# A change to a kernel

A Trainium2 kernel in raw Bass. Each change is traced through the code before it is run; then its result is given, and at the end why.

## The inputs

From the reference program:

~~~python
kernel_name = 'mk_prb_d4_jaxref_r8_775e81'
~~~

The reference program's inputs, by name, type and shape:

~~~text
L0_attn_inputs: float32 [16, 256, 128]
L0_attn_W_in: float32 [128, 512]
L0_attn_K_conv: float32 [4, 1, 256]
L0_attn_b_conv: float32 [256]
L0_attn_W_x: float32 [128, 96]
L0_attn_W_dt: float32 [64, 256]
L0_attn_b_dt: float32 [256]
L0_attn_A_log: float32 [256, 16]
L0_attn_D: float32 [256]
L0_attn_W_out: float32 [256, 128]
L0_attn_b_out: float32 [128]
L0_ffn_norm_weight: float32 [128]
L0_ffn_router_weight: float32 [16, 128]
L0_ffn_router_bias: float32 [16]
L0_ffn_fc1_weight: float32 [12, 512, 128]
L0_ffn_fc1_bias: float32 [12, 512]
L0_ffn_fc2_weight: float32 [12, 128, 512]
L0_ffn_fc2_bias: float32 [12, 128]
L0_ffn_constant_vectors: float32 [2, 128]
L1_attn_Wq: float32 [128, 128]
L1_attn_bq: float32 [128]
L1_attn_Wk: float32 [128, 128]
L1_attn_bk: float32 [128]
L1_attn_Wv: float32 [128, 128]
L1_attn_bv: float32 [128]
L1_attn_Wo: float32 [128, 128]
L1_attn_bo: float32 [128]
L1_ffn_w1: float32 [8, 352, 128]
L1_ffn_w2: float32 [8, 128, 352]
L1_ffn_w3: float32 [8, 352, 128]
L1_ffn_new_w1: float32 [1, 352, 128]
L1_ffn_new_w2: float32 [1, 128, 352]
L1_ffn_new_w3: float32 [1, 352, 128]
L1_ffn_gate_weight: float32 [8, 128]
L1_ffn_new_gate_weight: float32 [1, 128]
L1_ffn_gate_bias: float32 [1]
L2_attn_w_qkv: float32 [128, 384]
L2_attn_b_qkv: float32 [384]
L2_attn_a_q: float32 [8, 16]
L2_attn_b_q: float32 [16, 8]
L2_attn_a_v: float32 [8, 16]
L2_attn_b_v: float32 [16, 8]
L2_attn_w_proj: float32 [128, 128]
L2_attn_b_proj: float32 [128]
L2_ffn_ln_g: float32 [128]
L2_ffn_ln_b: float32 [128]
L2_ffn_attn_w: float32 [128, 128]
L2_ffn_attn_b: float32 [128]
L2_ffn_gate_w: float32 [128, 8]
L2_ffn_w1: float32 [8, 128, 512]
L2_ffn_b1: float32 [8, 512]
L2_ffn_w2: float32 [8, 512, 128]
L2_ffn_b2: float32 [8, 128]
L2_ffn_next_w: float32 [128, 128]
L2_ffn_next_b: float32 [128]
L3_attn_ln_g: float32 [128]
L3_attn_ln_b: float32 [128]
L3_attn_W_in: float32 [128, 640]
L3_attn_b_in: float32 [640]
L3_attn_W_out: float32 [256, 128]
L3_attn_b_out: float32 [128]
L3_attn_gamma_q: float32 [128]
L3_attn_beta_q: float32 [128]
L3_attn_gamma_k: float32 [128]
L3_attn_beta_k: float32 [128]
L3_ffn_wg: float32 [128, 8]
L3_ffn_w1: float32 [8, 128, 512]
L3_ffn_b1: float32 [8, 512]
L3_ffn_w2: float32 [8, 512, 128]
L3_ffn_b2: float32 [8, 128]
~~~

## The kernel

This version passes the check below. Parts that the changes do not touch are left out, as marked.

~~~python
from collections import namedtuple
from contextlib import ExitStack, contextmanager
import concourse.bass as bass
from concourse import mybir
F32 = mybir.dt.float32
BF16 = mybir.dt.bfloat16
I32 = mybir.dt.int32
ALU = mybir.AluOpType
ACT = mybir.ActivationFunctionType
AX_X = mybir.AxisListType.X
P = 128
D = 128
BATCH, T = 16, 256
N = BATCH * T
NT = N // P
QT = T // P
HEADS = 16
HD = D // HEADS
# ... lines 19 to 22 left out
DI, DS, DTR, TAPS = 256, 16, 64, 4
DC = DI // P
E0, CAP0, F0, FIRST_MLP0 = 16, 512, 512, 4
E1, H1 = 9, 352
H1_CUTS = [(0, 128), (128, 128), (256, 96)]
TILES1 = (2 * N + E1 * (P - 1)) // P
E2, F2 = 8, 512
EG = 256
E3, CAP3, F3 = 8, 640, 512
FC = F0 // P
class Names:
    pass
class Chain:
    def __init__(self, eng, sem, base=0):
        self.eng, self.sem, self.base, self.n = eng, sem, base, 0
# ... lines 38 to 46 left out
def section(nc, title, *names):
    sems = [nc.alloc_semaphore(f"{title}_{n}") for n in names]
    with ExitStack() as ctx:
        def sb(name, shape, dt=F32):
            return ctx.enter_context(nc.sbuf_tensor(f"{title}_{name}", shape, dt))
        yield namedtuple("Section", names + ("sems", "sb"))(*sems, sems, sb)
    nc.clear_and_free_semaphores(sems)
    nc.all_engine_barrier()
def rows(ap):
    return ap.rearrange("p a b -> p (a b)")
def setup(nc, g, t, x_in):
    with section(nc, "setup", "filled", "consts") as s, nc.Block() as block:
        @block.sync
        def _(sp):
            n = NT // len(x_in)
            for i, arrived in enumerate(x_in):
                sp.dma_start(g.x[:, i * n:(i + 1) * n, :],
                             t["x"].rearrange("(t p) d -> p t d", p=P)[:, i * n:(i + 1) * n, :]).then_inc(arrived, 16)
        @block.gpsimd
        def _(pool):
            for b, v in ((g.ident, 0.0), (g.ident_b, 0.0), (g.ones_b, 1.0), (g.before, 0.0),
                         (g.ones_row, 1.0), (g.zeros, 0.0)):
                nc.gpsimd.memset(b[:], v).then_inc(s.filled, 1)
            pool.wait_ge(s.filled, 6)
            for b in (g.ident, g.ident_b):
                nc.gpsimd.affine_select(out=b[:], in_=b[:], compare_op=ALU.not_equal, fill=1.0, base=0,
                                        pattern=[[-1, P]], channel_multiplier=1).then_inc(s.consts, 1)
            nc.gpsimd.affine_select(out=g.before[:], in_=g.before[:], compare_op=ALU.is_ge, fill=1.0, base=0,
                                    pattern=[[-1, P]], channel_multiplier=1).then_inc(s.consts, 1)
            pool.wait_ge(s.consts, 3)
def normalise(nc, g, title, src, dst, dst_t, scale_col=None, bias_col=None, pool_job=None,
# ... lines 78 to 80 left out
    with section(nc, title, "cols_in", "stats_done", "aggr_done", "var_ready", "std_ready", "rstd_step", "xn_ready",
                 "turned", "t_ready", "job_done", "router_in", "router_scaled", "zeroed", "logits_done", "row_in", "r2_step",
                 "r2_sqrt", "xr_ready") as s:
        W = s.sb("router", [P, max(n_exp, 1)])
# ... lines 85 to 97 left out
        with nc.Block() as block:
            @block.sync
            def _(sp):
# ... lines 101 to 119 left out
            def _(pool):
                if pool_job:
                    pool_job(pool, s.job_done)
            @block.vector
            def _(dve):
# ... lines 125 to 160 left out
            def _(pe):
# ... lines 162 to 186 left out
            def _(act):
                act.wait_ge(s.var_ready, 1)
                nc.scalar.activation(std[:], rstd[:], ACT.Sqrt).then_inc(s.std_ready, 1)
                if second:
                    act.wait_ge(s.r2_step, 3)
                    nc.scalar.activation(std2[:], var2[:], ACT.Sqrt).then_inc(s.r2_sqrt, 1)
                if n_cols:
                    act.wait_ge(s.cols_in, n_cols)
                for b in range(NT // G):
                    act.wait_ge(s.turned, b + 1)
                    to = dst_t[:, b * G * P:(b + 1) * G * P]
                    if scale_col is not None:
                        nc.scalar.activation(to, g.ps[:, b % LB, :], ACT.Identity, scale=cols[:, 0:1],
                                             bias=cols[:, 1:2]).then_inc(s.t_ready, 1)
                    else:
                        nc.scalar.copy(to, g.ps[:, b % LB, :]).then_inc(s.t_ready, 1)
                act.wait_ge(s.t_ready, NT // G)
# ... lines 204 to 215 left out
    c.step(v.tensor_tensor(var[:], var[:], inv[:], ALU.mult))
    c.step(v.tensor_scalar(var[:], var[:], -0.5, 1.5, ALU.mult, ALU.add))
    c.step(v.tensor_tensor(r2[:], var[:], inv[:], ALU.mult))
# ... lines 219 to 231 stand in the diff
    CH = 512
    NCH = N // CH
    KBC = 3 * 2 * DS
    W = 2 * DS
    FROM, BESIDE = 6, 5
    NEAR = (E0 - FIRST_MLP0) * CAP0
    with section(nc, "front", *ROUTE, "w_in", "xz_ready", "gate_ready", "gate_out0", "gate_out1", "act_done", "biased",
                 "b_out_in", "near_in", "delta_in", "dt_ready", "dtx_done", "z_ready", "zb_done", "high_done", "rem_done",
# ... lines 240 to 248 left out
        rem = s.sb("rem", [KBC, 2, CH])
        with ExitStack() as early:
            job = routing(nc, g, s, lambda name, shape, dt=F32: early.enter_context(
                nc.sbuf_tensor(f"route0_{name}", shape, dt)), t, "route0", E0, 2, CAP0, FIRST_MLP0, r, banks=(4, 5),
# ... lines 253 to 265 left out
        with nc.Block() as block:
            @block.sync
            def _(sp):
                sp.dma_start(bc[:], t["m_b_conv"]).then_inc(s.w_in, 16)
# ... lines 270 to 287 left out
            def _(pool):
                job.gpsimd(pool)
                pool.wait_ge(s.r_placed, 1)
                def pace(i):
                    if i < 12:
                        pool.wait_ge(s.xz_ready, AT_SCATTER + i // 2)
                scatter(nc, pool, scattered, g.xn, disp, r, 2, pace=pace)
            @block.tensor
            def _(pe):
# ... lines 297 to 346 left out
            def _(act):
                def high(ch):
                    act.wait_ge(s.dt_ready, ch + 1)
                    nc.scalar.copy(bc3[:, cols(ch)], g.ps[0:KBC, bc_bank(ch), :]).then_inc(s.high_done, 1)
# ... lines 351 to 406 left out
            def _(dve):
                def take(ch):
                    dve.wait_ge(s.dt_ready, ch + 1)
                    if ch >= 2:
                        dve.wait_ge(s.z_ready, ch - 1)
                        dve.wait_ge(s.split_done, ch - 1)
                    nc.vector.tensor_copy(dtx[:, ch % 2], g.ps[:, dt_bank(ch), :]).then_inc(s.dtx_done, 1)
                    dve.wait_ge(s.high_done, ch + 1)
                    nc.vector.tensor_tensor(rem[:, ch % 2], g.ps[0:KBC, bc_bank(ch), :], bc3[:, cols(ch)],
                                            ALU.subtract).then_inc(s.rem_done, 1)
                def give(ch):
# ... lines 418 to 423 left out
                    low = bc3[2 * W:3 * W, cols(ch)]
# ... lines 425 to 456 left out
def mamba_scan(nc, g, t, u, gate_d, delta, bc3, sel, disp, ybuf, r, scattered, f):
# ... lines 458 to 472 left out
    with section(nc, "scan", *names, "skip_made", "skip_used", "zeroed", "du_ready", "b_ready", "b_copied", "bu_made",
# ... lines 474 to 493 left out
        gate_in, ew_in, ex_in = (s.gate_in0, s.gate_in1), (s.ew_in0, s.ew_in1), (s.ex_in0, s.ex_in1)
# ... lines 495 to 503 left out
        with nc.Block() as block:
# ... lines 505 to 744 left out
            def _(dve):
# ... lines 746 to 799 left out
def scatter(nc, pool, done, src, disp, r, top, tiles=range(NT), pace=lambda i: None):
# ... lines 801 to 808 left out
def routing(nc, g, s, sb, t, title, n_exp, top, cap, first, r, banks=(1, 2), scale=None):
    E, K = n_exp, top
    LB, (POS, TOT) = 7, banks
    biased = title in ("route0", "route1")
    bias = sb("bias", [P, E])
# ... lines 814 to 844 left out
    def sync(sp):
        if title == "route0":
            sp.dma_start(bias[:], t["f0_router_b"].to_broadcast([P, E])).then_inc(s.r_in, 16)
        if title == "route1":
            sp.dma_start(bias[:], t["f1_gate_b"].to_broadcast([P, E])).then_inc(s.r_in, 16)
    def tensor(pe):
        pe.wait_ge(s.r_chosen, 1)
        ch = chosen[:].rearrange("p t e -> p (t e)")
        nc.tensor.matmul(g.ps[:, POS, 0:NT * E], g.before[:], ch, start=True, stop=True)
        nc.tensor.matmul(g.ps[:, TOT, 0:NT * E], g.ones_b[:], ch, start=True, stop=True).then_inc(s.r_pos, 1)
    def scalar(act):
        act.wait_ge(s.r_shift, 1)
        if title == "route0":
            nc.scalar.activation(val[:, 0, :], sm[:], ACT.Tanh, scale=0.5)
            nc.scalar.activation(val[:, 1, :], sm[:], ACT.Tanh, scale=-0.5).then_inc(s.r_exp, 1)
        else:
            nc.scalar.activation(p[:], lg[:], ACT.Sigmoid if title == "route1" else ACT.Exp
                                 ).then_inc(s.r_exp, 1)
    def vector(dve):
# ... lines 864 to 935 left out
        else:
# ... lines 937 to 948 left out
            dve.sem_inc(s.r_placed, 1)
# ... lines 950 to 968 left out
            else:
# ... lines 970 to 973 left out
                c.step(v.tensor_tensor(r.w[:], val[:], sm[:, None, :].to_broadcast([P, K, NT]), ALU.mult))
        dve.sem_inc(s.r_done, 1)
# ... lines 976 to 980 left out
        nc.gpsimd.iota(token[:], pattern=[[P, NT]], base=0, channel_multiplier=1,
                       allow_small_or_imprecise_dtypes=True).then_inc(s.r_iota, 1)
# ... lines 983 to 989 stand in the diff
        with nc.Block() as block:
# ... lines 991 to 996 stand in the diff
                    mix.tensor(pe)
                job.tensor(pe)
            @block.scalar
            def _(act):
                job.scalar(act)
            @block.vector
            def _(dve):
                if mix:
                    mix.first(dve)
                job.vector(dve)
                if mix:
                    mix.last(dve)
# ... lines 1009 to 1018 stand in the diff
    h = sb("h", [P, 2, H1])
    ht = sb("ht", [P, 2, len(H1_CUTS), P])
    yo = sb("yo", [P, 2, D])
    x_in, stored = (s.x_in0, s.x_in1), (s.stored0, s.stored1)
    def each(eng, body):
        body(0, 0, 0, 0, 2)
        body(1, 0, 1, 1, 2)
        with eng.Fori(1, NJ // 2 - 1) as it:
            for p in range(2):
# ... lines 1028 to 1036 stand in the diff
            sp.wait_ge(s.turned, j + 1)
            sp.dma_start(xin[:, p, :], disp[bass.ds(j * P, P), :]).then_inc(x_in[p], 16)
# ... lines 1039 to 1045 stand in the diff
            pe.wait_ge(x_in[p], (turn + 1) * 16)
            pe.wait_ge(s.y_out, j - 1)
            nc.tensor.transpose(g.ps[:, 4 * p, 0:P], xin[:, p, :], g.ident[:]).then_inc(s.turned, 1)
        def up(j, p):
            e = tile_expert(j)
            pe.wait_ge(s.xt_ready, j + 1)
            pe.wait_ge(s.h_ready, j + 1)
            for m in range(2):
                ins = nc.tensor.matmul(g.ps[:, 4 * p + 1 + m, 0:H1], xt[:, p, :],
                                       rows(w13[:, bass.ds(e, 1), m * H1:(m + 1) * H1]), start=True, stop=True)
            ins.then_inc(s.ab_ready, 1)
        def down(j, p):
            e = tile_expert(j)
            pe.wait_ge(s.ht_ready, j + 3)
# ... lines 1060 to 1065 left out
        def body(j, it, p, before, after):
# ... lines 1067 to 1070 left out
            pe.wait_ge(s.h_ready, j + 3)
            pe.wait_ge(s.ht_ready, j + 1)
# ... lines 1073 to 1075 left out
            ins.then_inc(s.ht_turned, 1)
# ... lines 1077 to 1079 left out
        nc.tensor.transpose(g.ps[:, 0, 0:P], xin[:, 0, :], g.ident[:]).then_inc(s.turned, 1)
        pe.wait_ge(x_in[1], 16)
        nc.tensor.transpose(g.ps[:, 4, 0:P], xin[:, 1, :], g.ident[:]).then_inc(s.turned, 1)
# ... lines 1083 to 1086 left out
    def scalar(act):
# ... lines 1088 to 1093 left out
        def body(j, it, p, before, after):
# ... lines 1095 to 1101 left out
            nc.scalar.copy(ht[0:n, p, 2, :], g.ps[0:n, 4 * p + 3, 2 * P:3 * P]).then_inc(s.ht_ready, 1)
        silu(0, 0)
        each(act, body)
    def vector(dve):
        dve.sem_inc(s.y_out, 2)
        dve.sem_inc(s.h_ready, 2)
        def take(j, p):
            dve.wait_ge(s.turned, j + 3)
            nc.vector.tensor_copy(xt[:, p, :], g.ps[:, 4 * p, 0:P]).then_inc(s.xt_ready, 1)
        def gated(j, p, reader):
            dve.wait_ge(s.a_ready, j + 1)
            if reader:
                dve.wait_ge(s.ht_turned, j - 1)
            nc.vector.tensor_tensor(h[:, p, :], g.ps[:, 4 * p + 2, 0:H1], a[:, p, :],
                                    ALU.mult).then_inc(s.h_ready, 1)
        def give(j, turn, p):
            dve.wait_ge(s.y_ready, j + 1)
            if not isinstance(turn, int) or turn:
                dve.wait_ge(stored[p], turn * 16)
            nc.vector.tensor_copy(yo[:, p, :], g.ps[:, 4 * p, P:2 * P]).then_inc(s.y_out, 1)
        def body(j, it, p, before, after):
            if before >= 2:
                give(j - 2, it - 1, p)
            if after >= 2:
                take(j + 2, p)
            if after >= 1:
                gated(j + 1, 1 - p, before >= 1)
        take(0, 0)
        take(1, 1)
# ... lines 1131 to 1134 left out
    def gpsimd(pool):
        def body(j, it, p, before, after):
            pool.wait_ge(s.y_out, j + 3)
            pool.dma_start(ybuf[bass.ds(j * P, P), :], yo[:, p, :]).then_inc(stored[p], 16)
        each(pool, body)
# ... lines 1140 to 1146 stand in the diff
        r = Names()
        r.rows_i = c.enter_context(nc.sbuf_tensor("rows1", [P, 2, NT], I32))
        r.scat_i = c.enter_context(nc.sbuf_tensor("places1", [P, 2, NT], I32))
        r.w = c.enter_context(nc.sbuf_tensor("w1", [P, 2, NT], F32))
        r.tile_e = c.enter_context(nc.sbuf_tensor("tile_e", [1, TILES1], I32))
        disp = nc.dram_tensor("disp1", (TILES1 * P, D), F32, kind="Internal").ap()
# ... lines 1153 to 1170 stand in the diff
        r.rows_i = c.enter_context(nc.sbuf_tensor("rows3", [P, 1, NT], I32))
        r.scat_i = c.enter_context(nc.sbuf_tensor("places3", [P, 1, NT], I32))
        r.w = c.enter_context(nc.sbuf_tensor("w3", [P, 1, NT], F32))
        disp = nc.dram_tensor("disp3", (E3 * CAP3, D), F32, kind="Internal").ap()
        ybuf = nc.dram_tensor("ybuf3", (E3 * CAP3, D), F32, kind="Internal").ap()
        normalise(nc, g, "norm3", g.x, g.xn, g.xn_t, router=t["f3_gate"], n_exp=E3, disp=disp)
        route(nc, g, t, "route3", E3, 1, CAP3, 0, r)
        gated_and_experts(nc, g, t, out, disp, ybuf, r)
def gated_and_experts(nc, g, t, out, disp, ybuf, r):
# ... lines 1180 to 1192 left out
    with section(nc, "gau", *names, "w_in", "rows_in", "r2_step", "r2_sqrt", "xs_ready", "turned", "xt_ready",
# ... lines 1194 to 1200 left out
        bv = s.sb("bv", [P, EG])
# ... lines 1202 to 1228 left out
        ex_in, ew_in, stored = (s.ex_in0, s.ex_in1), (s.ew_in0, s.ew_in1), (s.stored0, s.stored1)
# ... lines 1230 to 1237 left out
        with nc.Block() as block:
            @block.sync
            def _(sp):
# ... lines 1241 to 1277 left out
            def _(pool):
                for i in range(NT):
                    if i >= AHEAD:
                        pool.wait_ge(s.paced, i - AHEAD + 1)
                    pool.indirect_dma_start(disp, bass.IndirectOffsetOnAxis(ap=r.scat_i[:, 0, i:i + 1], axis=0),
                                            g.xn[:, i, :], None, bounds_check=disp.shape[0] - 1,
                                            oob_is_err=False).then_inc(s.scattered, 16)
                for p in range(2):
                    pool.wait_ge(stored[p], NC // 2 * 16)
                for i in range(NT):
                    pool.wait_ge(s.paced, min(Q_GATHER + i + 1, STEPS))
                    pool.indirect_dma_start(gb[:, i, :], None, ybuf,
                                            bass.IndirectOffsetOnAxis(ap=r.rows_i[:, 0, i:i + 1], axis=0),
                                            bounds_check=ybuf.shape[0] - 1,
                                            oob_is_err=False).then_inc(gathered[i // GRP], 16)
            @block.tensor
            def _(pe):
                pe.wait_ge(s.w_in, 144)
                def turn(b):
# ... lines 1297 to 1420 left out
            def _(act):
# ... lines 1422 to 1436 left out
                def take_turned(b):
# ... lines 1438 to 1442 left out
                    nc.scalar.activation(xt[:, b % 4], g.ps[:, Z_BANK, 0:T], ACT.Identity, scale=ln_g[:],
                                         bias=ln_b[:]).then_inc(s.xt_ready, 1)
                def silu_uz(b):
# ... lines 1446 to 1454 left out
                    for c in range(EC):
                        ins = nc.scalar.activation(ut[:, b % 2, c, :], g.ps[:, U_BANK, c * T:(c + 1) * T], ACT.Silu,
                                                   bias=bu[:, c:c + 1])
# ... lines 1458 to 1465 left out
                def hidden(c, half):
# ... lines 1467 to 1471 left out
                    for f in (2 * half, 2 * half + 1):
                        act.wait_ge(s.h_ready, 4 * c + f + 1)
                        nc.scalar.activation(eht[:, c % 2, f, 0:n * P], g.ps[:, H_BANK + f % 2, 0:n * P], ACT.Relu,
                                             bias=ew[:, e % 2, B1 + f:B1 + f + 1]).then_inc(s.act_done, 1)
# ... lines 1476 to 1497 left out
            def _(dve):
# ... lines 1499 to 1544 left out
                def take_tokens(c):
# ... lines 1546 to 1549 left out
                    if c >= 2:
                        dve.wait_ge(s.h_ready, 4 * (c - 1))
                    vv.tensor_copy(ext[:, c % 2, 0:n * P], g.ps[:, TY_BANK, 0:n * P]).then_inc(s.ext_ready, 1)
                def take_result(c):
# ... lines 1554 to 1557 left out
                    if c >= 2:
                        dve.wait_ge(stored[c % 2], c // 2 * 16)
# ... lines 1560 to 1584 left out
                    take_result(c - 1)
                    for n in combined_at(step):
                        combine(n)
# ... lines 1588 to 1670 stand in the diff
    NP = BATCH * PAIRS
    NG = HEADS // 4
    LEAD = 12
# ... lines 1674 to 1677 left out
    W = 3 * P if causal else 2 * T
# ... lines 1679 to 1682 left out
    FILLS = 4
    MID = 4 * PAIRS
    GRP = 4
# ... lines 1686 to 1697 stand in the diff
        wv_s = s.sb("wv", [P, D])
        wo_s = s.sb("wo", [P, D])
        bv_s = s.sb("bv", [P, D])
        bo_s = s.sb("bo", [P, D])
# ... lines 1702 to 1704 left out
        mb = s.sb("mb", [P, 2, PAIRS, 2 * (3 if causal else 2)])
        if causal:
# ... lines 1707 to 1709 left out
        qk_in = (s.qk_in0, s.qk_in1, s.qk_in2, s.qk_in3)
        mx_in = (s.mx_in0, s.mx_in1)
        gathered = s.sems[:NGRP]
        def weights(sp):
            for dst, src in ((wv_s, wv), (wo_s, wo), (bv_s, bv), (bo_s, bo)):
                sp.dma_start(dst[:], src).then_inc(s.w_in, 16)
# ... lines 1716 to 1726 left out
        def early_load(sp, b, half):
            sp.wait_ge(s.filled, FILLS)
            load_half(sp, b, half)
        def fill_beside(dve):
            nc.vector.memset(ks[:, 2:4], -1.0).then_inc(s.filled, 1)
            nc.vector.memset(mb[:], 0.0).then_inc(s.filled, 1)
        def fill(pool):
            nc.gpsimd.memset(ks[:, 0:2], -1.0).then_inc(s.filled, 1)
            nc.gpsimd.memset(vx[:], 0.0).then_inc(s.filled, 1)
            n_consts = 0
            if causal:
                for c in (half_eye, ahead_k, ahead_q):
                    nc.gpsimd.memset(c[:], 0.0).then_inc(s.consts, 1)
                n_consts += 3
                pool.wait_ge(s.consts, 3)
                for at in (0, HR):
                    for h in range(2):
                        e, k, q = (c[at:at + HR, h, :] for c in (half_eye, ahead_k, ahead_q))
                        nc.gpsimd.affine_select(out=e, in_=e, compare_op=ALU.not_equal, fill=1.0, base=h * HR,
                                                pattern=[[-1, P]], channel_multiplier=1).then_inc(s.consts, 1)
                        nc.gpsimd.affine_select(out=k, in_=k, compare_op=ALU.is_ge, fill=-1e30, base=h * HR,
                                                pattern=[[-1, P]], channel_multiplier=1).then_inc(s.consts, 1)
                        nc.gpsimd.affine_select(out=q, in_=q, compare_op=ALU.is_ge, fill=-1e30, base=-h * HR,
                                                pattern=[[1, P]], channel_multiplier=-1).then_inc(s.consts, 1)
                        n_consts += 3
                pool.wait_ge(s.consts, n_consts)
            pool.wait_ge(s.filled, FILLS)
            nc.gpsimd.memset(vx[:, :, :, :, HD:HD + 1], 1.0).then_inc(s.ones_set, 1)
# ... lines 1755 to 1765 stand in the diff
        pr = s.sb("pr", [P, RING, 2, W])
        ot = s.sb("ot", [P, 2, NG, T])
        rc = s.sb("rc", [P, 2, HEADS])
        on = s.sb("on", [P, QT, D])
        on_t = s.sb("on_t", [P, T])
        if moe:
            gb = s.sb("gb", [P, NT, D])
            gathered_rows = (g.xn, gb)
            job = moe(s, s.sb)
        if dense:
            job = dense(s, s.sb)
        def fetch_step(n):
            return MID + 1 + n * 3 // 2
        def due_sums(step):
            if not moe:
# ... lines 1781 to 1786 left out
        def last_sums():
            return range(sum(len(due_sums(step)) for step in steps), 2 * NT) if moe else []
# ... lines 1789 to 1793 left out
        with nc.Block() as block:
            @block.sync
            def _(sp):
                def load(b):
                    for half in range(2):
                        load_half(sp, b, half)
                def top(b):
                    sp.wait_ge(s.mt_ready, b + 1)
                    for half in range(2):
# ... lines 1803 to 1814 stand in the diff
                        load(b + BUFS)
                    if (moe or dense) and (b + 1) * PAIRS == MID:
# ... lines 1817 to 1822 stand in the diff
                    scatter(nc, pool, r.scattered, g.xn, disp, r, 2, range(cut, NT),
                            lambda i: pool.wait_ge(s.m_ready, (i - cut) * 7 // 4 + 1))
                    job.gpsimd(pool)
                    for n in range(2 * NT):
                        i, k = divmod(n, 2)
                        pool.wait_ge(s.s_ready, fetch_step(n))
                        pool.indirect_dma_start(gathered_rows[k][:, i, :], None, ybuf,
                                                bass.IndirectOffsetOnAxis(ap=r.rows_i[:, k, i:i + 1], axis=0),
                                                bounds_check=ybuf.shape[0] - 1,
# ... lines 1832 to 1837 stand in the diff
                    if j == 0:
                        pe.wait_ge(qk_in[p], (b // BUFS + 1) * LOADS)
                    if step >= 1:
# ... lines 1841 to 1843 left out
                    for q in range(QT):
                        lo, hi = ((0, P), (P, 3 * P))[q] if causal else (q * T, (q + 1) * T)
                        for half in range(2):
                            rows_of = slice(half * HR, half * HR + KR)
                            ins = nc.tensor.matmul(g.ps[:, 2 * m_slot(i) + half, lo:hi],
                                                   qs[rows_of, p, j, q * P:(q + 1) * P], ks[rows_of, p, j, 0:hi - lo],
                                                   start=True, stop=not causal)
                        if causal:
# ... lines 1852 to 1964 left out
                    if b >= 1 and j == OUT:
                        project_out(b - 1)
            @block.scalar
# ... lines 1968 to 1973 stand in the diff
                    if i >= RING:
                        act.wait_ge(s.pv_done, i // 2 - 1)
                    at = 2 * s_slot(i)
                    nc.scalar.activation(pr[:, i % RING], g.ps[:, at:at + 2, 0:W], ACT.Exp,
                                         scale=scale).then_inc(s.p_ready, 1)
                def take_outputs(gi):
                    act.wait_ge(s.pv_done, gi + 1)
                    nc.scalar.copy(ot[:, gi // NG % 2, gi % NG, :], g.ps[:, O_BANK, 0:T]).then_inc(s.o_taken, 1)
                for step in steps:
# ... lines 1983 to 1985 left out
                    if (moe or dense) and step == MID:
                        job.scalar(act)
# ... lines 1988 to 1990 left out
                    if b >= 1 and j == BACK:
                        act.wait_ge(s.back_turned, b)
                        nc.scalar.copy(on_t[:], g.ps[:, MISC, 0:T]).then_inc(s.back_done, 1)
                    if 0 <= b + 1 < BATCH and j == TURN:
# ... lines 1995 to 1997 left out
                        nc.scalar.copy(mt[:, (b + 1) % 2, :], g.ps[0:4 * PAIRS, MISC, 0:T]).then_inc(s.mt_ready, 1)
            @block.vector
            def _(dve):
# ... lines 2001 to 2006 stand in the diff
                    at = 2 * m_slot(i)
                    if causal:
# ... lines 2009 to 2015 left out
                def split_maximum(b):
                    c = Chain(dve, s.m_step, b * (3 if causal else 1))
# ... lines 2018 to 2026 left out
                    v.tensor_tensor(m2[:, :, :, 1, :], found.rearrange("p j g n -> p n g j"), m2[:, :, :, 0, :],
                                    ALU.subtract).then_inc(s.nm_ready, 1)
                def normal(b, q):
# ... lines 2030 to 2033 left out
                    v.reciprocal(rc[:, q, :], o[:, :, HD]).then_inc(s.r_step, 1)
                    dve.wait_ge(s.r_step, 2 * b + q + 1)
                    v.tensor_tensor(on[:, q, :].rearrange("p (h d) -> p h d", d=HD), o[:, :, 0:HD],
                                    rc[:, q, :, None].to_broadcast([P, HEADS, HD]), ALU.mult).then_inc(s.n_done, 1)
# ... lines 2038 to 2045 left out
                for step in steps:
# ... lines 2047 to 2049 left out
                    if (moe or dense) and step == MID:
                        dve.wait_ge(s.out_done, MID // PAIRS - 1)
                        job.vector(dve)
# ... lines 2053 to 2058 left out
                    if 0 <= b + 1 < BATCH and j == VALUES:
                        dve.wait_ge(s.v_ready, b + 2)
                        v.tensor_tensor(vx[:, (b + 1) % 2, :, :, 0:HD],
                                        g.ps[:, MISC, 0:QT * D].rearrange("p (k h d) -> p k h d", k=QT, h=HEADS),
                                        bv_s[:, None, :].to_broadcast([P, QT, D]).rearrange(
# ... lines 2064 to 2069 stand in the diff
                            dve.wait_ge(s.f_added, E2)
                        xs = g.x[:, (b - 1) * QT:b * QT, :]
                        v.tensor_tensor(xs, xs, g.ps[:, MISC, 0:QT * D].rearrange("p (k d) -> p k d", k=QT),
# ... lines 2073 to 2081 left out
def lora_buffers(sb):
    k = Names()
# ... lines 2084 to 2095 left out
def lora_mix(nc, g, s, sb, k, in_done, out):
    LORA_SCALE = 2.0
    Q, V, QW, VW, B_BANK = 0, 3, 4, 6, 5
    a, bb, eye, w, bi = k.a, k.bb, k.eye, k.w, k.bi
    mix = sb("mix", [P, 2, P])
    products, weights = (Q, V), (QW, VW)
    def tensor(pe):
        for i in range(2):
            pe.wait_ge(in_done[i], 80)
            for c in range(2):
                ins = nc.tensor.matmul(g.ps[:, products[i], 0:P], a[:, i, c, :], bb[:, i, c, :], start=(c == 0),
                                       stop=(c == 1))
            ins.then_inc(s.m_product, 1)
        for i in range(2):
            pe.wait_ge(s.m_mixed, i + 1)
            nc.tensor.matmul(g.ps[:, weights[i], 0:P], w[:, i, :], mix[:, i, :], start=True, stop=True)
            if i == 0:
                ins = nc.tensor.matmul(g.ps[:, B_BANK, 0:1], mix[:, 0, :], bi[:, 0:1], start=True, stop=True)
            else:
                ins = nc.tensor.matmul(g.ps[:, B_BANK, P:2 * P], bi[:, 1:2].to_broadcast([P, P]), mix[:, 1, :],
                                       start=True, stop=True)
            ins.then_inc(s.m_both, 1)
    def first(dve):
# ... lines 2119 to 2122 left out
    def last(dve):
        dve.wait_ge(s.m_both, 2)
        nc.vector.tensor_copy(out.wq[:], g.ps[:, QW, 0:P]).then_inc(s.m_taken, 1)
        nc.vector.tensor_copy(out.bq[:], g.ps[:, B_BANK, 0:1]).then_inc(s.m_taken, 1)
        nc.vector.tensor_copy(out.wv[:], g.ps[:, VW, 0:P]).then_inc(s.m_taken, 1)
        nc.vector.tensor_copy(out.bv[:], g.ps[:, B_BANK, P:2 * P]).then_inc(s.m_taken, 1)
        dve.wait_ge(s.m_taken, 4)
    job = Names()
    job.tensor, job.first, job.last = tensor, first, last
    return job
# ... lines 2133 to 2139 stand in the diff
    C = MB * RUN
    CT = C // P
    W2, B1, B2, WN = FC * P, 2 * FC * P, 2 * FC * P + FC, 2 * FC * P + FC + 1
# ... lines 2143 to 2161 left out
    w_in = (s.fw_in0, s.fw_in1)
# ... lines 2163 to 2166 left out
    def load_weights(sp, e):
        sp.dma_start(w[:, e % 2], t["f2_packed"][e]).then_inc(w_in[e % 2], 16)
    def weights(sp):
        for dst, src in ((ln_g, t["f2_g"]), (ln_b, t["f2_b"]), (aw, t["f2_aw"]), (nw, t["f2_nw"]), (ab, t["f2_ab"]),
                         (nb, t["f2_nb"].to_broadcast([P, D]))):
            sp.dma_start(dst[:], src).then_inc(s.fc_in, 16)
        load_weights(sp, 0)
        load_weights(sp, 1)
    def sync(sp):
        for e in range(2, E2):
            sp.wait_ge(s.f_yt, e - 1)
            load_weights(sp, e)
# ... lines 2179 to 2191 left out
    def tensor(pe):
        pe.wait_ge(s.fc_in, 96)
        def turn(e):
# ... lines 2195 to 2249 left out
    def scalar(act):
        nc.scalar.preload_act_table(ACT.Gelu)
        act.wait_ge(s.fc_in, 96)
        def take_turned(e):
# ... lines 2254 to 2258 left out
            nc.scalar.activation(x2[:, e % 2], g.ps[:, T_BANK, :], ACT.Identity, scale=ln_g[:],
                                 bias=ln_b[:]).then_inc(s.f_x2, 1)
        def gelu(e, half):
            if e >= 1 and half == 0:
                act.wait_ge(s.f_y, e)
            for f in (2 * half, 2 * half + 1):
                act.wait_ge(s.f_up, e * FC + f + 1)
                nc.scalar.activation(ht[:, f, :], g.ps[:, H_BANK + f, :], ACT.Gelu,
                                     bias=w[:, e % 2, B1 + f:B1 + f + 1]).then_inc(s.f_act, 1)
# ... lines 2268 to 2322 left out
    job = Names()
    job.weights, job.sync, job.gpsimd, job.tensor, job.scalar, job.vector = weights, sync, gpsimd, tensor, scalar, vector
    job.root, job.variance, job.factor = root, variance, factor
    return job
def layer0(nc, g, t, x_in):
    with ExitStack() as l:
        n = (E0 - FIRST_MLP0) * CAP0
        disp = nc.dram_tensor("disp0", (n, D), F32, kind="Internal").ap()
        ybuf = nc.dram_tensor("ybuf0", (n + 2 + N + 1, D), F32, kind="Internal").ap()
# ... lines 2332 to 2335 left out
        bc3 = l.enter_context(nc.sbuf_tensor("bc3", [3 * 2 * DS, N], BF16))
# ... lines 2337 to 2348 left out
        with ExitStack() as c:
            f.w = c.enter_context(nc.sbuf_tensor("w_in_sb", [P, 2 * DI], F32))
            f.wk = c.enter_context(nc.sbuf_tensor("w_taps", [P, TAPS, DI], F32))
            def weights(sp):
                sp.dma_start(f.w[:], t["m_w_in"]).then_inc(m.taps_in, 16)
                sp.dma_start(f.wk[:], t["m_taps"].to_broadcast([P, TAPS, DI])).then_inc(m.taps_in, 16)
            def pool_job(pool, done):
                state_selection(nc, pool, sel, m.sel_set)
                pool.wait_ge(m.taps_in, 32)
                nc.gpsimd.tensor_tensor(f.wk[:], f.w[:, None, 0:DI].to_broadcast([P, TAPS, DI]), f.wk[:],
                                        ALU.mult).then_inc(m.taps_scaled, 1)
                pool.wait_ge(m.taps_scaled, 1)
# ... lines 2361 to 2365 left out
def program(nc, t, out):
    with ExitStack() as ctx:
        def sb(name, shape, dt=F32):
            return ctx.enter_context(nc.sbuf_tensor(name, shape, dt))
        g = Names()
        g.ps = ctx.enter_context(nc.psum_tensor("banks", [P, 8, 512], F32))
        g.x = sb("x_tok", [P, NT, D])
        g.xn = sb("xn_tok", [P, NT, D])
        g.xn_t = sb("xn_t", [P, N])
# ... lines 2375 to 2377 left out
        g.before = sb("before", [P, P], BF16)
# ... lines 2379 to 2383 left out
        m.wq, m.wv, m.bq, m.bv = sb("wq2", [P, D]), sb("wv2", [P, D]), sb("bq2", [P, 1]), sb("bv2", [P, D])
# ... lines 2385 to 2411 left out
        w1, b1, w2, b2 = (np.asarray(a) for a in (w1, b1, w2, b2))
        e, _, f = w1.shape
# ... lines 2414 to 2423 left out
    w1, w2, w3, gate = (np.concatenate([np.asarray(i["L1_ffn_" + k]), np.asarray(i["L1_ffn_new_" + k])])
                        for k in ("w1", "w2", "w3", "gate_weight"))
# ... lines 2426 to 2428 left out
    w2 = np.pad(w2.transpose(0, 2, 1), ((0, 0), (0, len(H1_CUTS) * P - H1), (0, 0)))
# ... lines 2430 to 2458 left out
    w_in, b_in = np.asarray(i["L3_attn_W_in"]), np.asarray(i["L3_attn_b_in"])
# ... lines 2460 to 2481 left out
~~~

## The check

Each version is built for the chip and then run in the instruction-level simulator with its race detector on. The run must end, and the outputs must be finite and agree with the reference within bounds. A version can fail by a data race, a semaphore race, a deadlock, NaN or inf, wrong values, a read of memory that it has not written, or a refusal by the build. The simulator fills memory that was never written with NaN and refuses most reads of bytes that still belong to an earlier tile.

## Change 1, to the kernel above

~~~diff
--- before.py
+++ after.py
@@ -219,13 +219,6 @@
 def second_factor(nc, g, dve, step, root, var, std, inv, r2):
     second_variance(nc, g, dve, step, var)
     second_root(nc, dve, step, root, var, std, inv, r2)
-def in_turn(eng, n, stage):
-    stage(0, 0, 0, True, False)
-    stage(1, 0, 1, True, True)
-    with eng.Fori(1, n // 2) as it:
-        for p in range(2):
-            stage(it * 2 + p, it, p, True, True)
-    stage(n, 0, 0, False, True)
 def mamba_front(nc, g, t, u, gate_d, delta, bc3, r, disp, ybuf, scattered, f):
     SHIFTS = ((1, 0), (0, -1), (2, 1), (3, 2))
     AT_COUNT, AT_SIGMOID, AT_SCATTER = 3, 3, 7
@@ -983,7 +976,7 @@
     job = Names()
     job.sync, job.tensor, job.scalar, job.vector, job.gpsimd = sync, tensor, scalar, vector, gpsimd
     return job
-def route(nc, g, t, title, n_exp, top, cap, first, r, mixes=None):
+def route(nc, g, t, title, n_exp, top, cap, first, r, mixes=None, prefetch=None):
     with section(nc, title, *ROUTE, *MIX) as s:
         job = routing(nc, g, s, s.sb, t, title, n_exp, top, cap, first, r)
         mix = mixes(s, s.sb) if mixes else None
@@ -991,6 +984,8 @@
             @block.sync
             def _(sp):
                 job.sync(sp)
+                if prefetch:
+                    prefetch(sp)
             @block.tensor
             def _(pe):
                 if mix:
@@ -1009,10 +1004,8 @@
             @block.gpsimd
             def _(pool):
                 job.gpsimd(pool)
-def grouped(nc, g, s, sb, t, disp, ybuf, r):
+def grouped(nc, g, s, sb, disp, ybuf, r, w13, w2):
     NJ = TILES1
-    w13 = sb("w13", [P, E1, 2 * H1])
-    w2 = sb("w2", [P, E1, len(H1_CUTS) * D])
     xin = sb("xin", [P, 2, D])
     xt = sb("xt", [P, 2, P])
     a = sb("a", [P, 2, H1])
@@ -1028,9 +1021,6 @@
                 body(it * 2 + p, it, p, 2, 2)
         body(NJ - 2, NJ // 2 - 1, 0, 2, 1)
         body(NJ - 1, NJ // 2 - 1, 1, 2, 0)
-    def weights(sp):
-        sp.dma_start(w13[:], t["f1_w13"]).then_inc(s.ew_in, 16)
-        sp.dma_start(w2[:], t["f1_w2"]).then_inc(s.ew_in, 16)
     def sync(sp):
         sp.wait_ge(r.scattered, 2 * NT * 16)
         def body(j, it, p, before, after):
@@ -1039,7 +1029,7 @@
         each(sp, body)
     def tensor(pe):
         pe.sem_inc(s.turned, 2)
-        pe.wait_ge(s.ew_in, 32)
+        pe.wait_ge(r.weights_in, 32)
         def tile_expert(j):
             return pe.value_load(r.tile_e[0:1, bass.ds(j, 1)], min_val=0, max_val=E1 - 1)
         def transpose(j, turn, p):
@@ -1140,7 +1130,7 @@
         for p in range(2):
             pool.wait_ge(stored[p], NJ // 2 * 16)
     job = Names()
-    job.weights, job.sync, job.tensor, job.scalar, job.vector, job.gpsimd = weights, sync, tensor, scalar, vector, gpsimd
+    job.sync, job.tensor, job.scalar, job.vector, job.gpsimd = sync, tensor, scalar, vector, gpsimd
     return job
 def layer1(nc, g, t, m_out):
     with ExitStack() as c:
@@ -1153,18 +1143,23 @@
         ybuf = nc.dram_tensor("ybuf1", (TILES1 * P, D), F32, kind="Internal").ap()
         qp = nc.dram_tensor("q1_parts", (3, D, N), BF16, kind="Internal").ap()
         kp = nc.dram_tensor("k1_parts", (3, D, N), BF16, kind="Internal").ap()
+        m = c.enter_context(section(nc, "moe1", "scattered", "weights_in"))
+        r.scattered, r.weights_in = m.scattered, m.weights_in
+        w13 = c.enter_context(nc.sbuf_tensor("grouped_w13", [P, E1, 2 * H1], F32))
+        w2 = c.enter_context(nc.sbuf_tensor("grouped_w2", [P, E1, len(H1_CUTS) * D], F32))
+        def weights(sp):
+            sp.dma_start(w13[:], t["f1_w13"]).then_inc(r.weights_in, 16)
+            sp.dma_start(w2[:], t["f1_w2"]).then_inc(r.weights_in, 16)
         with section(nc, "mixes", "mix_in0", "mix_in1") as mixes:
             k = lora_buffers(mixes.sb)
             normalise(nc, g, "norm1", g.x, g.xn, g.xn_t, router=t["f1_gate"], n_exp=E1, disp=disp,
                       prefetch=lambda sp: lora_loads(sp, t, k, mixes.sems))
             route(nc, g, t, "route1", E1, 2, None, 0, r,
-                  mixes=lambda s, sb: lora_mix(nc, g, s, sb, k, mixes.sems, m_out))
-        m = c.enter_context(section(nc, "moe1", "scattered"))
-        r.scattered = m.scattered
+                  mixes=lambda s, sb: lora_mix(nc, g, s, sb, k, mixes.sems, m_out), prefetch=weights)
         CUT = 8
-        attention(nc, g, "att1", ("qk1", t["a1_wq"], t["a1_bq"], t["a1_wk"], t["a1_bk"]), t["a1_wv"], t["a1_bv"].to_broadcast([P, D]), t["a1_wo"],
+        attention(nc, g, "att1", (t["a1_wq"], t["a1_bq"], t["a1_wk"], t["a1_bk"]), t["a1_wv"], t["a1_bv"].to_broadcast([P, D]), t["a1_wo"],
                   t["a1_bo"].to_broadcast([P, D]), qp, kp, True, HD ** -0.5,
-                  lambda s, sb: grouped(nc, g, s, sb, t, disp, ybuf, r), CUT, disp, ybuf, r)
+                  lambda s, sb: grouped(nc, g, s, sb, disp, ybuf, r, w13, w2), CUT, disp, ybuf, r)
 def layer3(nc, g, t, out):
     with ExitStack() as c:
         r = Names()
@@ -1588,83 +1583,100 @@
                 for n in range(NGRP):
                     if combine_step(n) >= STEPS:
                         combine(n)
-def project_parts(nc, g, title, wq, bq, wk, bk, q_parts, k_parts, weights, early_load, pool_job, vector_job):
+PROJECT = ("p_w_in", "p_mm", "p_yq", "p_yk", "p_high", "p_rem", "p_mid", "p_low", "p_stored0", "p_stored1", "p_stored2",
+           "p_stored3")
+def projections(nc, g, s, sb, wq, bq, wk, bk, q_parts, k_parts, early_load):
     CH = 512
     NCH = N // CH
-    EARLY = 3
-    with section(nc, title, "w_in", "mm_ready", "y_done", "high_done", "rem_done", "mid_done", "low_done", "stored0",
-                 "stored1", "job_done") as s:
-        w = s.sb("w", [P, 2, D])
-        b = s.sb("b", [P, 2])
-        y = s.sb("y", [P, 2, 2, CH])
-        rem = s.sb("rem", [P, 2, 2, CH])
-        parts = s.sb("parts", [P, 2, 3, 2, CH], BF16)
-        stored = (s.stored0, s.stored1)
-        with nc.Block() as block:
-            @block.sync
-            def _(sp):
-                for i, (wn, bn) in enumerate(((wq, bq), (wk, bk))):
-                    sp.dma_start(w[:, i, :], wn).then_inc(s.w_in, 16)
-                    sp.dma_start(b[:, i:i + 1], bn).then_inc(s.w_in, 16)
-                weights(sp)
-                for ch in range(NCH):
-                    p = ch % 2
-                    sp.wait_ge(s.low_done, ch + 1)
-                    for m, out in ((0, q_parts), (1, k_parts)):
-                        sp.dma_start(out[:, :, ch * CH:(ch + 1) * CH].rearrange("a r t -> r a t"),
-                                     parts[:, p, :, m]).then_inc(stored[p], 16)
-                    if ch == EARLY:
-                        sp.wait_ge(stored[0], 32)
-                    if EARLY <= ch < EARLY + 4:
-                        early_load(sp, (ch - EARLY) // 2, (ch - EARLY) % 2)
-                for p in range(2):
-                    sp.wait_ge(stored[p], NCH // 2 * 32)
-            @block.gpsimd
-            def _(pool):
-                pool_job(pool)
-            @block.tensor
-            def _(pe):
-                pe.wait_ge(s.w_in, 64)
-                pe.sem_inc(s.y_done, 2)
-                def stage(ch, turn, p, now, prev):
-                    if now:
-                        pe.wait_ge(s.y_done, ch + 1)
-                        for m in range(2):
-                            ins = nc.tensor.matmul(g.ps[:, 2 * p + m, :], w[:, m, :], g.xn_t[:, bass.ds(ch * CH, CH)],
-                                                   start=True, stop=True)
-                        ins.then_inc(s.mm_ready, 1)
-                in_turn(pe, NCH, stage)
-            @block.vector
-            def _(dve):
-                vector_job(dve)
-                dve.wait_ge(s.w_in, 64)
-                def stage(ch, turn, p, now, prev):
-                    if now:
-                        dve.wait_ge(s.mm_ready, ch + 1)
-                        for m in range(2):
-                            ins = nc.vector.tensor_scalar(y[:, p, m, :], g.ps[:, 2 * p + m, :], b[:, m:m + 1], None,
-                                                          ALU.add)
-                        ins.then_inc(s.y_done, 1)
-                    if prev:
-                        dve.wait_ge(s.mid_done, ch)
-                        nc.vector.tensor_tensor(parts[:, 1 - p, 2], rem[:, 1 - p], parts[:, 1 - p, 1],
-                                                ALU.subtract).then_inc(s.low_done, 1)
-                    if now:
-                        dve.wait_ge(s.high_done, ch + 1)
-                        nc.vector.tensor_tensor(rem[:, p], y[:, p], parts[:, p, 0], ALU.subtract
-                                                ).then_inc(s.rem_done, 1)
-                in_turn(dve, NCH, stage)
-            @block.scalar
-            def _(act):
-                def stage(ch, turn, p, now, prev):
-                    if now:
-                        if not isinstance(turn, int):
-                            act.wait_ge(stored[p], turn * 32)
-                        act.wait_ge(s.y_done, ch + 3)
-                        nc.scalar.copy(parts[:, p, 0], y[:, p]).then_inc(s.high_done, 1)
-                        act.wait_ge(s.rem_done, ch + 1)
-                        nc.scalar.copy(parts[:, p, 1], rem[:, p]).then_inc(s.mid_done, 1)
-                in_turn(act, NCH, stage)
+    EARLY, PB = 3, 4
+    w = sb("p_w", [P, 2, D])
+    b = sb("p_b", [P, 2])
+    y = sb("p_y", [P, 2, 2, CH])
+    rem = sb("p_rem", [P, 2, 2, CH])
+    parts = sb("p_parts", [P, PB, 3, 2, CH], BF16)
+    stored = (s.p_stored0, s.p_stored1, s.p_stored2, s.p_stored3)
+    def weights(sp):
+        for i, (wn, bn) in enumerate(((wq, bq), (wk, bk))):
+            sp.dma_start(w[:, i, :], wn).then_inc(s.p_w_in, 16)
+            sp.dma_start(b[:, i:i + 1], bn).then_inc(s.p_w_in, 16)
+    def sync(sp):
+        for ch in range(NCH):
+            sp.wait_ge(s.p_low, ch + 1)
+            for m, out in ((0, q_parts), (1, k_parts)):
+                sp.dma_start(out[:, :, ch * CH:(ch + 1) * CH].rearrange("a r t -> r a t"),
+                             parts[:, ch % PB, :, m]).then_inc(stored[ch % PB], 16)
+            if ch == EARLY:
+                sp.wait_ge(stored[0], 32)
+            if EARLY <= ch < EARLY + 4:
+                early_load(sp, (ch - EARLY) // 2, (ch - EARLY) % 2)
+        for p in range(PB):
+            sp.wait_ge(stored[p], NCH // PB * 32)
+    def tensor(pe):
+        pe.wait_ge(s.p_w_in, 64)
+        for ch in range(NCH):
+            if ch >= 2:
+                pe.wait_ge(s.p_yq, ch - 1)
+                pe.wait_ge(s.p_yk, ch - 1)
+            for m in range(2):
+                ins = nc.tensor.matmul(g.ps[:, 2 * (ch % 2) + m, :], w[:, m, :], g.xn_t[:, ch * CH:(ch + 1) * CH],
+                                       start=True, stop=True)
+            ins.then_inc(s.p_mm, 1)
+        pe.wait_ge(s.p_yq, NCH)
+        pe.wait_ge(s.p_yk, NCH)
+    def vector(dve):
+        dve.wait_ge(s.p_w_in, 64)
+        def take(ch):
+            dve.wait_ge(s.p_mm, ch + 1)
+            if ch >= 2:
+                dve.wait_ge(s.p_rem, ch - 1)
+                dve.wait_ge(s.p_high, ch - 1)
+            nc.vector.tensor_scalar(y[:, ch % 2, 0, :], g.ps[:, 2 * (ch % 2), :], b[:, 0:1], None,
+                                    ALU.add).then_inc(s.p_yq, 1)
+        def remainder(ch):
+            dve.wait_ge(s.p_high, ch + 1)
+            if ch >= 2:
+                dve.wait_ge(s.p_low, ch - 1)
+            nc.vector.tensor_tensor(rem[:, ch % 2], y[:, ch % 2], parts[:, ch % PB, 0],
+                                    ALU.subtract).then_inc(s.p_rem, 1)
+        def low(ch):
+            dve.wait_ge(s.p_mid, ch + 1)
+            nc.vector.tensor_tensor(parts[:, ch % PB, 2], rem[:, ch % 2], parts[:, ch % PB, 1],
+                                    ALU.subtract).then_inc(s.p_low, 1)
+        take(0)
+        for ch in range(NCH):
+            if ch + 1 < NCH:
+                take(ch + 1)
+            remainder(ch)
+            if ch >= 1:
+                low(ch - 1)
+        low(NCH - 1)
+    def scalar(act):
+        act.wait_ge(s.p_w_in, 64)
+        def take(ch):
+            act.wait_ge(s.p_mm, ch + 1)
+            if ch >= 2:
+                act.wait_ge(s.p_rem, ch - 1)
+            nc.scalar.activation(y[:, ch % 2, 1, :], g.ps[:, 2 * (ch % 2) + 1, :], ACT.Identity,
+                                 bias=b[:, 1:2]).then_inc(s.p_yk, 1)
+        def high(ch):
+            act.wait_ge(s.p_yq, ch + 1)
+            act.wait_ge(s.p_yk, ch + 1)
+            if ch >= PB:
+                act.wait_ge(stored[ch % PB], ch // PB * 32)
+            nc.scalar.copy(parts[:, ch % PB, 0], y[:, ch % 2]).then_inc(s.p_high, 1)
+        def middle(ch):
+            act.wait_ge(s.p_rem, ch + 1)
+            nc.scalar.copy(parts[:, ch % PB, 1], rem[:, ch % 2]).then_inc(s.p_mid, 1)
+        take(0)
+        high(0)
+        for ch in range(NCH):
+            if ch + 1 < NCH:
+                take(ch + 1)
+                high(ch + 1)
+            middle(ch)
+    job = Names()
+    job.weights, job.sync, job.tensor, job.vector, job.scalar = weights, sync, tensor, vector, scalar
+    return job
 def attention(nc, g, title, project, wv, bv, wo, bo, q_parts, k_parts, causal, scale, moe=None, cut=0, disp=None,
               ybuf=None, r=None, dense=None):
     PAIRS = HEADS // 2
@@ -1686,12 +1698,12 @@
     NGRP = NT // GRP
     names = [f"gathered{j}" for j in range(NGRP)]
     if moe:
-        names += ["ew_in", "x_in0", "x_in1", "turned", "xt_ready", "ab_ready", "a_ready", "h_ready", "ht_turned", "ht_ready",
+        names += ["x_in0", "x_in1", "turned", "xt_ready", "ab_ready", "a_ready", "h_ready", "ht_turned", "ht_ready",
                   "y_ready", "y_out", "stored0", "stored1", "combined"]
     if dense:
         names += ["fc_in", "fw_in0", "fw_in1", "f_r2", "f_sqrt", "f_xs", "f_turned", "f_x2", "f_att", "f_xa", "f_up", "f_act",
                   "f_y", "f_yt", "f_z", "f_zb", "f_zg", "f_added"]
-    with section(nc, title, *names, "w_in", "filled", "ones_set", "consts", "biased", "qk_in0", "qk_in1", "qk_in2", "qk_in3",
+    with section(nc, title, *names, *PROJECT, "w_in", "filled", "ones_set", "consts", "biased", "qk_in0", "qk_in1", "qk_in2", "qk_in3",
                  "mx_in0", "mx_in1", "m_ready", "m_taken", "m_step", "nm_ready", "turned_nm", "mt_ready",
                  "s_ready", "p_ready", "pv_done", "o_taken", "ot_turned", "r_step", "n_done", "back_turned",
                  "back_done", "v_ready", "vx_ready", "out_ready", "out_done", "job_done") as s:
@@ -1755,11 +1767,12 @@
             if moe:
                 scatter(nc, pool, r.scattered, g.xn, disp, r, 2, range(0, cut))
             pool.wait_ge(s.w_in, 64)
-            nc.gpsimd.tensor_tensor(g.x[:], g.x[:], bo_s[:, None, :].to_broadcast([P, NT, D]),
-                                    ALU.add).then_inc(s.biased, 1)
-            pool.wait_ge(s.ones_set, 1)
-            pool.wait_ge(s.biased, 1)
-        project_parts(nc, g, *project, q_parts, k_parts, weights, early_load, fill, fill_beside)
+            for i in range(0, NT, 2):
+                nc.gpsimd.tensor_tensor(g.x[:, i:i + 2, :], g.x[:, i:i + 2, :],
+                                        bo_s[:, None, :].to_broadcast([P, 2, D]), ALU.add).then_inc(s.biased, 1)
+        with ExitStack() as early:
+            parts = projections(nc, g, s, lambda name, shape, dt=F32: early.enter_context(
+                nc.sbuf_tensor(f"{title}_{name}", shape, dt)), *project, q_parts, k_parts, early_load)
         m = s.sb("m", [P, PAIRS, 2, QT])
         m2 = s.sb("m2", [P, QT, 2, 2, PAIRS], BF16)
         mt = s.sb("mt", [4 * PAIRS, 2, T], BF16)
@@ -1803,12 +1816,16 @@
                         sp.dma_start(qs[half * HR + KR:half * HR + KM, b % BUFS],
                                      mt[half * 2 * PAIRS:(half + 1) * 2 * PAIRS, b % 2, :]
                                      ).then_inc(mx_in[b % 2], 16)
+                parts.weights(sp)
+                weights(sp)
+                parts.sync(sp)
                 load(2)
                 top(0)
-                load(3)
                 for b in range(BATCH - 1):
                     top(b + 1)
-                    if b == 1 and (moe or dense):
+                    if b == 0:
+                        load(3)
+                    if b == 1 and dense:
                         job.weights(sp)
                     if b + BUFS < BATCH:
                         sp.wait_ge(s.s_ready, (b + 1) * PAIRS)
@@ -1817,6 +1834,7 @@
                         job.sync(sp)
             @block.gpsimd
             def _(pool):
+                fill(pool)
                 if dense:
                     job.gpsimd(pool)
                 if moe:
@@ -1832,6 +1850,9 @@
                                                 oob_is_err=False).then_inc(gathered[i // GRP], 16)
             @block.tensor
             def _(pe):
+                parts.tensor(pe)
+                if causal:
+                    pe.wait_ge(s.consts, 15)
                 def maximum(i):
                     b, j = divmod(i, PAIRS)
                     p, step = b % BUFS, i - LEAD
@@ -1968,6 +1989,7 @@
             def _(act):
                 if dense:
                     job.root(act)
+                parts.scalar(act)
                 nc.scalar.preload_act_table(ACT.Exp)
                 def exponent(i):
                     act.wait_ge(s.s_ready, i + 1)
@@ -2001,6 +2023,10 @@
                 v = nc.vector
                 if dense:
                     job.variance(dve)
+                fill_beside(dve)
+                parts.vector(dve)
+                dve.wait_ge(s.w_in, 64)
+                dve.wait_ge(s.ones_set, 1)
                 def reduce(i):
                     b, j = divmod(i, PAIRS)
                     dve.wait_ge(s.m_ready, i + 1)
@@ -2064,6 +2090,8 @@
                                             "p k (h d) -> p k h d", h=HEADS), ALU.add).then_inc(s.vx_ready, 1)
                     if b >= 1 and j == OUT:
                         dve.wait_ge(s.out_ready, b)
+                        if b == 1:
+                            dve.wait_ge(s.biased, NT // 2)
                         if sums:
                             dve.wait_ge(s.combined, sums)
                         if dense and step >= MID:
@@ -2133,7 +2161,7 @@
 def attn2(nc, g, t, m):
     qp = nc.dram_tensor("q2_parts", (3, D, N), BF16, kind="Internal").ap()
     kp = nc.dram_tensor("k2_parts", (3, D, N), BF16, kind="Internal").ap()
-    attention(nc, g, "att2", ("qk2", m.wq[:], m.bq[:], t["a2_wk"], t["a2_bk"]), m.wv[:], m.bv[:], t["a2_wo"], t["a2_bo"].to_broadcast([P, D]), qp, kp, False, HD ** -0.5,
+    attention(nc, g, "att2", (m.wq[:], m.bq[:], t["a2_wk"], t["a2_bk"]), m.wv[:], m.bv[:], t["a2_wo"], t["a2_bo"].to_broadcast([P, D]), qp, kp, False, HD ** -0.5,
               dense=lambda s, sb: dense_experts(nc, g, s, sb, t))
 def dense_experts(nc, g, s, sb, t):
     MB, RUN = 2, N // 2 // E2
~~~

### Trace

1. The hunks in order.
 - `in_turn` is removed; its only printed users were in `project_parts`.
 - `route` gains `prefetch`, called on SP after `job.sync`.
 - `grouped` takes `w13`, `w2` as arguments, and PE waits `r.weights_in` 32 in place of `s.ew_in`.
 - `layer1` opens section `moe1` earlier, allocates `w13`/`w2` and loads them during route1.
 - `project_parts` becomes `projections`: buffers p_w, p_b, p_y, p_rem, p_parts (4 slots), PSUM banks 0-3, twelve `p_*` semaphores.
 - `attention` drops `ew_in`, adds `PROJECT`, splits the bias add into 16, frees the projection buffers through `early` before `m`, `m2`, `mt`, `pr`, and runs everything in one block.
 - SP moves `load(3)`; PE, ACT, DVE and Pool run their projection or fill part before the attention steps; DVE gains waits on w_in, ones_set and biased; both calls drop the title from the tuple.

2. Weights of layer 1. `weights(sp)` increments `r.weights_in` by 16 twice, and `pe.wait_ge(r.weights_in, 32)` takes the full sum. The buffers live in `c`, outside section `mixes`, so nothing printed reuses their bytes before the end of layer1. `ew_in` has no printed user left.

3. Can the chunk loop deadlock? PE does chunks 0 and 1 freely and chunk 2 waits p_yq 1, p_yk 1. DVE: take0, take1, rem0 (p_high 1), take2 (p_rem 1, p_high 1), rem1 (p_high 2), low0 (p_mid 1). ACT: take0, high0, take1, high1 (p_yq 2), mid0 (p_rem 1), take2, high2 (p_yq 3), mid1 (p_rem 2). Each wait is met by work earlier on its own queue or another. Middle trip: `high(4)` waits stored[0] 32, which chunk 0's two DMAs give. At the end, `low(7)` waits p_mid 8, and stored[p] reaches 64 = 8//4*32. No cycle.

4. Hazards inside the loop. y[ch%2] is rewritten by DVE after p_rem and p_high of ch-2, and by ACT after p_rem of ch-2. rem[ch%2] is rewritten after `p_low` ch-1; that low had waited `p_mid` ch-1, so ACT's read is over as well. DVE reads bank 2*(ch%2) and ACT the next one, so the two readers never share a bank; PE rewrites both only after p_yq and p_yk. ACT reads its own y half only after waiting `p_yk`. All are ordered.

5. stored[0] at ch 3: only chunk 0 has used slot 0, so 32 means both of its DMAs. Batches 0 and 1 are tokens 0-511, exactly chunk 0. Chunk 4 is stored after this wait. `load(2)` follows the final stored waits. The early loads wait `s.filled` 4: two memsets by DVE before `parts.vector`, two by Pool at the head of `fill`. Reachable.

6. Does moving `load(3)` starve PE? Batch 3's maxima begin at i = 24, step 12 with LEAD 12. `top(1)` needs batch 1's maxima, i up to 15, which do not depend on batch 3. SP goes on to load(3). No cycle.

7. Constants. Causal fill gives 3 + 2*2*3 = 15, which PE waits for. PE never waits `s.w_in`, though it reads wv_s. DVE waits w_in 64 before its first `reduce`; PE's value work for batch 0 lies at step -8 or later, after several maxima in few bank pairs. The recycling waits on DVE are in left-out lines, but with eight banks PE cannot run that far without DVE. bv_s is covered by DVE's own wait.

8. g.x biases: 16 increments, `NT // 2` = 16, and DVE waits before the first residual add at b == 1. Later sums start around MID, after s_ready values that depend on this progress.

9. Freed bytes reused, in stack order. p_w 1024, p_b 8, p_y 8192, p_rem 8192, p_parts 4*3*2*512*2 = 24576: about 41992 in all. Over them come m 128, m2 128, mt 1024, then pr. `act.wait_ge(s.pv_done, i // 2 - 1)` fits RING = 4, so pr is 12288 (causal) or 16384 bytes.
 - m, m2 (DVE) lie over p_w, last read by PE's chunk 7; DVE waited p_mm 8.
 - mt (ACT) lies over p_w, p_b and the head of p_y; ACT waited p_mm 8, p_yq 8, p_rem 8.
 - pr (ACT) lies over p_y, p_rem and perhaps p_parts. Scores need the maximum rows of `top(0)`, issued after SP waited p_low 8 and every stored; PE's wait on mx_in is left out, but the rows are loaded for it.

10. PSUM handover: PE ends `parts.tensor` with p_yq 8 and p_yk 8, so banks 0-3 are read out before any maximum.

11. The dense job. `job.variance(dve)` and `job.root(act)` run before `parts.vector` and `parts.scalar`, yet `job = dense(s, s.sb)` is allocated after `early` closes. In att2, 1280 + 16384 + ot 8192 + rc 128 + on 1024 + on_t 1024 = about 28032. Could its var and std lie below 41992, under p_parts, and be overwritten before `factor` reads them? The order and sizes in `dense_experts` are left out; w alone is 2*1029*4 = 8232 bytes, with ht and x2 at 8192 and 4096. The position, and whether those statistics come from that `sb`, cannot be settled from the printed lines. This stays open.

12. Space: in layer1 the early 42 KB is smaller than what replaces it (pr, ot, gb and the grouped buffers), so the attention peak does not grow from it. Operands of the new instructions are legal: GpSimd touches only SBUF, and VectorE takes one PSUM tensor input at most.

13. Weighing: every printed dependency of the merged block closes. The riskiest printed access is ACT's pr over p_parts, closed by SP's `sp.wait_ge(stored[p], NCH // PB * 32)` ahead of `top(0)`. The open danger is the early dense statistics under p_parts, which would show as wrong values in the layer 2 result. The forecast is a pass, with little margin because of step 11.

Verdict before the run: it passes the check (chance of passing: 54 in 100).

### Result

The version read memory that it had not written, or went out of bounds.

~~~text
RuntimeError: Attempt to read data for sbuf tensor att2_std (id: 205) accessed memory that's potentially conflicting with
  - att2_p_parts (line 1774, 
~~~

## Trying a fix

Step 11 names this danger and leaves it open: `att2_std` comes from the dense job allocated after `early` closes, so it shares bytes with `att2_p_parts` (line 1774, `projections`). Allocating that job before `early` separates all its buffers, including any its Pool part writes early.

~~~diff
--- before.py
+++ after.py
@@ -1771,4 +1771,6 @@
                 nc.gpsimd.tensor_tensor(g.x[:, i:i + 2, :], g.x[:, i:i + 2, :],
                                         bo_s[:, None, :].to_broadcast([P, 2, D]), ALU.add).then_inc(s.biased, 1)
+        if dense:
+            job = dense(s, s.sb)
         with ExitStack() as early:
             parts = projections(nc, g, s, lambda name, shape, dt=F32: early.enter_context(
@@ -1786,6 +1788,4 @@
             gathered_rows = (g.xn, gb)
             job = moe(s, s.sb)
-        if dense:
-            job = dense(s, s.sb)
         def fetch_step(n):
             return MID + 1 + n * 3 // 2
~~~

The dense buffers now live before, through and after the projections, so the statistics keep their bytes with no new wait. The layer 2 peak can grow by about 41992 - 28032 = 13960 bytes per partition; whether that fits rests on left-out sizes, but likely does. Layer 1 is unchanged. A race in the left-out dense Pool part or attention waits could still have been hidden by this stop. Chance of passing: 77 in 100.

The patched version passed the check.

The run confirms that separating the dense buffers from the projection buffers removes the refused read and that layer 2 still fits in SBUF; the patched version was not run on a chip. The patch cures the fault, adds no wait and gives up no overlap between engines. It gives up only the reuse of the freed projection bytes by the dense buffers in att2. The run does not show which left-out instruction made the read.

## Why change 1 failed

The rule, as the check states it, is that most reads of bytes that still belong to an earlier tile are refused. Closing `early` frees bytes while the kernel is being written; it orders no engine. Before the change, `project_parts` had its own `section`, which ended with `nc.all_engine_barrier()` before the attention block started the dense job. By the code a chip would likely be harmed too: copies into `parts` would overwrite a `std` still needed (not run).

The trace in hindsight. Step 11 found the place and the pair of lifetimes, then left it open, and step 13 still forecast a pass. Steps 9 and 11 gave 41992 bytes freed and about 28032 allocated before the dense buffers. With RING = 4, as step 9 infers it, roughly 13960 bytes of those buffers would fall under `p_parts` on a stack allocator. Whether `std` was among the first was not printed, but the risk deserved the verdict. Step 13 also expected the failure to show as wrong values, though the check refuses most reads of bytes that still belong to an earlier tile.

Step 9 tested the reuse only for `m`, `m2`, `mt` and `pr`, all first used after the projections; the dense buffers used before them belonged there. Step 7 says "step -8 or later" for PE's first value work. The printed `if 0 <= b + 1 < BATCH and j == VALUES` shows only where DVE takes the values; PE's value work and the recycling waits are in left-out lines. So the printed lines do not close PE's read of `wv_s`, for which no wait on `s.w_in` is printed; the patched version leaves those lines as they were and passed.

To carry over. When scratch buffers are freed at build time and their code is merged into one block, list every later allocation over those bytes and check that its first use is ordered after the scratch's last use on every queue, or that its last use is ordered before the scratch's first. Look especially at a job started ahead of the scratch code.
